# Attention weight loads and hi/lo splits done in halves, first batch's value projections moved to later slots, finer waits around the softmax

A Trainium2 kernel in raw Bass, reviewed for correctness before it was run.

## The reference

~~~python
import numpy as np
import jax
import jax.numpy as jnp
def _softmax(x, axis=-1):
    return jax.nn.softmax(x, axis=axis)
def _gelu(x):
    return jax.nn.gelu(x, approximate=True)
def _silu(x):
    return jax.nn.silu(x)
def _sigmoid(x):
    return jax.nn.sigmoid(x)
def _layernorm(x, axis=-1, eps=1e-05):
    m = jnp.mean(x, axis=axis, keepdims=True)
    v = jnp.var(x, axis=axis, keepdims=True)
    return (x - m) / jnp.sqrt(v + eps)
def _scatter_add(tgt, idx, src, axis=0):
    return tgt.at[idx].add(src)
def _segment_sum(src, seg, n):
    return jax.ops.segment_sum(src, seg, n)
kernel_name = 'mk_seq_preln_d1_jaxref_r8_1265df'
def setup_inputs(seed: int=0):
    np.random.seed(seed)
    _w = jnp.asarray
    def _L0_attn_setup():
        import jax, jax.numpy as jnp
        import numpy as np
        N_HEADS, D_MODEL, D_HEAD = (16, 128, 64)
        BATCH, SEQ = (2, 256)
        INIT_RANGE = 0.02
        IGNORE = -100000.0
        key = jax.random.key(seed)
        ks = jax.random.split(key, 5)
        x = jax.random.normal(ks[0], (BATCH, SEQ, D_MODEL), dtype=jnp.float32)
        Qs = jax.random.normal(ks[1], (N_HEADS, D_MODEL, D_HEAD), dtype=jnp.float32) * INIT_RANGE
        Ks = jax.random.normal(ks[2], (N_HEADS, D_MODEL, D_HEAD), dtype=jnp.float32) * INIT_RANGE
        Vs = jax.random.normal(ks[3], (N_HEADS, D_MODEL, D_HEAD), dtype=jnp.float32) * INIT_RANGE
        O = jax.random.normal(ks[4], (N_HEADS, D_HEAD, D_MODEL), dtype=jnp.float32) * INIT_RANGE
        Qbs = jnp.zeros((N_HEADS, D_HEAD), dtype=jnp.float32)
        Kbs = jnp.zeros((N_HEADS, D_HEAD), dtype=jnp.float32)
        Vbs = jnp.zeros((N_HEADS, D_HEAD), dtype=jnp.float32)
        Ob = jnp.zeros((D_MODEL,), dtype=jnp.float32)
        return {'normalized_resid_pre': x, 'Qs': Qs, 'Qbs': Qbs, 'Ks': Ks, 'Kbs': Kbs, 'Vs': Vs, 'Vbs': Vbs, 'O': O, 'Ob': Ob}
    _L0_attn_in = _L0_attn_setup()
    def _L0_ffn_setup():
        import jax, jax.numpy as jnp
        import numpy as np
        BLOCK = 16
        _GRID = jnp.array([0.0, 0.5, 1.0, 1.5, 2.0, 3.0, 4.0, 6.0], dtype=jnp.float32)
        _MID = jnp.array([0.25, 0.75, 1.25, 1.75, 2.5, 3.5, 5.0], dtype=jnp.float32)
        def fp4_quant_dequant(x):
            shape = x.shape
            xb = x.reshape(shape[:-1] + (shape[-1] // BLOCK, BLOCK))
            scale = jnp.max(jnp.abs(xb), axis=-1, keepdims=True) / 6.0
            scale = jnp.maximum(scale, jnp.float32(1e-12))
            xn = xb / scale
            idx = jnp.searchsorted(_MID, jnp.abs(xn))
            q = _GRID[idx] * jnp.sign(xn) * scale
            return q.reshape(shape)
        def fp4_linear(x, w):
            xq = fp4_quant_dequant(x)
            wq = fp4_quant_dequant(w)
            return jnp.einsum('bsk,nk->bsn', xq, wq)
        key = jax.random.key(seed)
        k1, k2, k3, k4 = jax.random.split(key, 4)
        H, I = (128, 352)
        x = jax.random.normal(k1, (4, 512, H), dtype=jnp.float32)
        w_gate = jax.random.normal(k2, (I, H), dtype=jnp.float32) * 0.02
        w_up = jax.random.normal(k3, (I, H), dtype=jnp.float32) * 0.02
        w_down = jax.random.normal(k4, (H, I), dtype=jnp.float32) * 0.02
        return {'x': x, 'w_gate': w_gate, 'w_up': w_up, 'w_down': w_down}
    _L0_ffn_in = _L0_ffn_setup()
    _d = {'L0_attn_normalized_resid_pre': _L0_attn_in['normalized_resid_pre'], 'L0_attn_Qs': _L0_attn_in['Qs'], 'L0_attn_Qbs': _L0_attn_in['Qbs'], 'L0_attn_Ks': _L0_attn_in['Ks'], 'L0_attn_Kbs': _L0_attn_in['Kbs'], 'L0_attn_Vs': _L0_attn_in['Vs'], 'L0_attn_Vbs': _L0_attn_in['Vbs'], 'L0_attn_O': _L0_attn_in['O'], 'L0_attn_Ob': _L0_attn_in['Ob'], 'L0_ffn_w_gate': _L0_ffn_in['w_gate'], 'L0_ffn_w_up': _L0_ffn_in['w_up'], 'L0_ffn_w_down': _L0_ffn_in['w_down']}
    _x0 = _d['L0_attn_normalized_resid_pre']
    _d['L0_attn_normalized_resid_pre'] = jax.random.normal(jax.random.fold_in(jax.random.key(seed), 1), (16, 512, 128), dtype=_x0.dtype)
    del _x0
    return _d
def reference(L0_attn_normalized_resid_pre, L0_attn_Qs, L0_attn_Qbs, L0_attn_Ks, L0_attn_Kbs, L0_attn_Vs, L0_attn_Vbs, L0_attn_O, L0_attn_Ob, L0_ffn_w_gate, L0_ffn_w_up, L0_ffn_w_down):
    def _L0_attn_ref(normalized_resid_pre, Qs, Qbs, Ks, Kbs, Vs, Vbs, O, Ob):
        import jax, jax.numpy as jnp
        import numpy as np
        N_HEADS, D_MODEL, D_HEAD = (16, 128, 64)
        BATCH, SEQ = (2, 256)
        INIT_RANGE = 0.02
        IGNORE = -100000.0
        x = normalized_resid_pre
        q = jnp.einsum('bpd,hdk->bphk', x, Qs) + Qbs
        k = jnp.einsum('bpd,hdk->bphk', x, Ks) + Kbs
        v = jnp.einsum('bpd,hdk->bphk', x, Vs) + Vbs
        scores = jnp.einsum('bqhk,bKhk->bhqK', q, k) / np.sqrt(D_HEAD).astype(np.float32)
        S = scores.shape[-1]
        causal = jnp.triu(jnp.ones((S, S), dtype=bool), k=1)
        scores = jnp.where(causal, jnp.float32(IGNORE), scores)
        attn = jax.nn.softmax(scores, axis=-1)
        z = jnp.einsum('bKhk,bhqK->bqhk', v, attn)
        out = jnp.einsum('bqhk,hkd->bqd', z, O) + Ob
        return out
    def _L0_ffn_ref(x, w_gate, w_up, w_down):
        import jax, jax.numpy as jnp
        import numpy as np
        BLOCK = 16
        _GRID = jnp.array([0.0, 0.5, 1.0, 1.5, 2.0, 3.0, 4.0, 6.0], dtype=jnp.float32)
        _MID = jnp.array([0.25, 0.75, 1.25, 1.75, 2.5, 3.5, 5.0], dtype=jnp.float32)
        def fp4_quant_dequant(x):
            shape = x.shape
            xb = x.reshape(shape[:-1] + (shape[-1] // BLOCK, BLOCK))
            scale = jnp.max(jnp.abs(xb), axis=-1, keepdims=True) / 6.0
            scale = jnp.maximum(scale, jnp.float32(1e-12))
            xn = xb / scale
            idx = jnp.searchsorted(_MID, jnp.abs(xn))
            q = _GRID[idx] * jnp.sign(xn) * scale
            return q.reshape(shape)
        def fp4_linear(x, w):
            xq = fp4_quant_dequant(x)
            wq = fp4_quant_dequant(w)
            return jnp.einsum('bsk,nk->bsn', xq, wq)
        gate = fp4_linear(x, w_gate)
        y = fp4_linear(x, w_up)
        h = jax.nn.silu(gate) * y
        return fp4_linear(h, w_down)
    x = L0_attn_normalized_resid_pre
    x = x + _L0_attn_ref(_layernorm(x, axis=-1), L0_attn_Qs, L0_attn_Qbs, L0_attn_Ks, L0_attn_Kbs, L0_attn_Vs, L0_attn_Vbs, L0_attn_O, L0_attn_Ob)
    x = x + _L0_ffn_ref(_layernorm(x, axis=-1), L0_ffn_w_gate, L0_ffn_w_up, L0_ffn_w_down)
    return x
_drawn_inputs = setup_inputs
def setup_inputs(seed=0):
    import zlib
    import numpy as np
    out = dict(_drawn_inputs(seed))
    spreads = {'L0_attn_Qbs': (0.0, 0.8),
     'L0_attn_Kbs': (0.0, 0.8),
     'L0_attn_Vbs': (0.0, 0.1),
     'L0_attn_Ob': (0.0, 0.1)}
    factors = {'L0_attn_Qs': 8.0,
     'L0_attn_Ks': 8.0,
     'L0_attn_Vs': 3.448,
     'L0_ffn_w_gate': 5.78,
     'L0_ffn_w_up': 5.667,
     'L0_ffn_w_down': 5.7}
    for name, (base, spread) in spreads.items():
        noise = np.random.default_rng([zlib.crc32(name.encode()), seed]).standard_normal(out[name].shape)
        drawn = base * np.exp(spread * noise) if base else spread * noise
        out[name] = jnp.asarray(drawn.astype(out[name].dtype))
    for name, factor in factors.items():
        out[name] = (out[name] * factor).astype(out[name].dtype)
    return out
~~~

## The kernel before

This version passed the check below.

Parts that the change does not touch are left out, as marked.

~~~python
import concourse.bass as bass
from concourse import mybir
from contextlib import ExitStack
def preln_block_kernel(nc, x, wq, bq, wk, bk, wv, bv, wo, bo, w_gate, w_up, w_down, out):
    f32, f32r, i32 = mybir.dt.float32, mybir.dt.float32r, mybir.dt.int32
    bf16 = mybir.dt.bfloat16
    ALU, ACT, AX = mybir.AluOpType, mybir.ActivationFunctionType, mybir.AxisListType
    NB, SEQ, D = x.shape
    NH, _, DH = wq.shape
    NI = w_gate.shape[0]
    P = 128
    NT = SEQ // P
    NPAIR = NH // 2
    PAIRS, DUOS = NB * NPAIR, NB * NT // 2
    ICH = [(a, min(P, NI - a)) for a in range(0, NI, P)]
    BLK = 16
    XBLK, HBLK = D // BLK, NI // BLK
    EPS, MASKED = 1e-5, -1e30
    ROUND = 1.5 * 2 ** 22
    SHRINK = 1 - 2.0 ** -22
    EXPONENT = 0x7F800000
    CHUNKS = [[(3, 0)], [(2, 0), (0, 384)], [(1, 0)]]
    CHUNK_AT = [0, 512, 1024]
    AT = {i: CHUNK_AT[c] + o for c, ch in enumerate(CHUNKS) for i, o in ch}
    PLEN = 1280
    LOAD, XSTAT, XNORM, XT, VPROJ, PROJ = 32, 31, 30, 29, 27, 21
    SCORE, PT, PV, OPROJ, RES, FIN = 20, 19, 18, 18, 12, 10
    FSTAT, FX1, FX2, FXT, FUP, FH1, FH2, FH3, FH4, FHT, FY = 9, 8, 7, 7, 6, 5, 4, 3, 2, 1, 1
    WQUANT, WT = -18, -10
# ... lines 30 to 32 left out
    with ctx:
        def sb(name, shape, dt=f32):
            return ctx.enter_context(nc.sbuf_tensor(name, shape, dt))
        def sem(name):
            return ctx.enter_context(nc.semaphore(name))
        wq_in = sb("wq_in", [P, NH, DH])
        wk_in = sb("wk_in", [P, NH, DH])
        wv_in = sb("wv_in", [P, NH, DH])
        brow = sb("brow", [3 * NPAIR, P])
        bcol = sb("bcol", [P, 3 * NPAIR])
# ... lines 43 to 49 left out
        half_pow = sb("half_pow", [P, NT])
        w_hi = [sb(f"w{n}_hi", [P, NH * DH], f32r) for n in "qkv"]
        w_lo = [sb(f"w{n}_lo", [P, NH * DH], f32r) for n in "qkv"]
        wgT = sb("wgT", [P, NI])
        wuT = sb("wuT", [P, NI])
# ... lines 55 to 60 left out
        xn = sb("xn", [P, NT, D])
        x_hi = sb("x_hi", [P, 2, SEQ], f32r)
        x_lo = sb("x_lo", [P, 2, SEQ], f32r)
        q_sb = sb("q_sb", [P, 2, SEQ])
        k_sb = sb("k_sb", [P, 2, SEQ])
        v1 = sb("v1", [P, 2, NT, NH, DH])
        sc = sb("sc", [P, 2, 2, PLEN])
        negmax = sb("negmax", [P, 2, 2, NT])
# ... lines 69 to 87 left out
        y_out = sb("y_out", [P, 2, 2, D])
        xm, xs, xr = [sb(f"xq_{k}", [P, 2, 2 * XBLK]) for k in ("max", "scale", "rec")]
        xy, xe = sb("xq_y", [P, 2, 2 * D]), sb("xq_e", [P, 2, 2 * D])
        hm, hs, hr = [sb(f"hq_{k}", [P, 2, 2 * HBLK]) for k in ("max", "scale", "rec")]
        hy, he = sb("hq_y", [P, 2, 2 * NI]), sb("hq_e", [P, 2, 2 * NI])
        bank = [ctx.enter_context(nc.psum_tensor(f"bank{i}", [P, 512], f32)) for i in range(8)]
        RING = 7
        acc = bank[7]
        passed = sem("passed")
        ld_qk, ld_b, ld_v, ld_o, ld_f = sem("ld_qk"), sem("ld_b"), sem("ld_v"), sem("ld_o"), sem("ld_f")
        consts_set = sem("consts_set")
        b_turned, b_set = sem("b_turned"), sem("b_set")
        whi_set, wlo_set = sem("whi_set"), sem("wlo_set")
        wquant, wt_done, wt_taken = sem("wquant"), sem("wt_done"), sem("wt_taken")
        x_loaded = [sem("x_loaded0"), sem("x_loaded1")]
        res_loaded = [sem("res_loaded0"), sem("res_loaded1")]
        x_stats, x_rstd, x_normed = sem("x_stats"), sem("x_rstd"), sem("x_normed")
        xt_done, xhi_done, xlo_done = sem("xt_done"), sem("xhi_done"), sem("xlo_done")
        v_done, v_taken = sem("v_done"), sem("v_taken")
        q_done, q_taken, k_done, k_taken = sem("q_done"), sem("q_taken"), sem("k_done"), sem("k_taken")
        s_done = [sem(f"s_done{c}") for c in range(3)]
        s_maxed = [[sem(f"s_maxed{c}{h}") for h in "ab"] for c in range(3)]
        exp_done = [sem(f"exp_done{c}") for c in range(3)]
        r_done = [sem(f"r_done{c}") for c in range(3)]
        p_normed = [sem(f"p_normed{c}") for c in range(3)]
        pt_done = [sem(f"pt_done{n}") for n in range(5)]
        pt_taken = [sem(f"pt_taken{n}") for n in range(5)]
        z_done, zt_taken, o_done, attn_taken = sem("z_done"), sem("zt_taken"), sem("o_done"), sem("attn_taken")
# ... lines 116 to 129 left out
        class Slot:
            def __init__(self, t):
                self.t = t
            def due(self, lead, limit, every=1, phase=0):
                n = self.t + lead - phase
                return n // every if n % every == 0 and 0 <= n // every < limit else None
            def due_duo(self, lead):
                n = self.t + lead
                if n < 4 * (DUOS - 2):
                    return self.due(lead, DUOS, 4)
                n -= 4 * (DUOS - 2)
                return DUOS - 2 + n if n < 2 else None
        def walk(do):
            for t in range(-LOAD, PAIRS):
                do(Slot(t))
        ring, bank_at = [], {}
        def take_bank(kind, k, freed, until):
            n = len(ring)
            if n >= RING:
                nc.tensor.wait_ge(*ring[n - RING])
            ring.append((freed, until))
            bank_at[kind, k] = bank[n % RING]
            return bank[n % RING]
        block = ctx.enter_context(nc.Block())
        @block.tensor
        def _(pe):
            def split3(dst, st, mv):
                nc.tensor.matmul(dst, st[0], mv[0], start=True, stop=False)
                nc.tensor.matmul(dst, st[0], mv[1], start=False, stop=False)
                return nc.tensor.matmul(dst, st[1], mv[0], start=False, stop=True)
            pe.wait_ge(consts_set, 1)
            def do(s):
                hs, ht, pj, pv, po = (s.due(v, PAIRS) for v in (SCORE, PT, PROJ, PV, OPROJ))
                vn, bx, bf = s.due(VPROJ, PAIRS), s.due(XT, NB, NPAIR), s.due(FIN, NB, NPAIR)
                fx, fu, fh, fy = (s.due_duo(v) for v in (FXT, FUP, FHT, FY))
                def biases():
                    pe.wait_ge(ld_b, 16 * 3)
                    nc.tensor.transpose(acc[:, 0:3 * NPAIR], brow[:, :], ident[0:3 * NPAIR, 0:3 * NPAIR]).then_inc(b_turned, 1)
                def ffn_weights():
                    pe.wait_ge(wquant, 2 * len(ICH) + 1)
                    for n, w in enumerate((wg_in, wu_in)):
                        to = take_bank("w", n, wt_taken, n + 1)
                        for c, (a, m) in enumerate(ICH):
                            last = nc.tensor.transpose(to[:, a:a + m], w[0:m, c, :], ident[0:m, 0:m])
                        last.then_inc(wt_done, 1)
                    to = take_bank("w", 2, wt_taken, 3)
                    for c, (a, m) in enumerate(ICH):
                        last = nc.tensor.transpose(to[0:m, P * c:P * c + P], wd_in[:, a:a + m], ident[:, :])
                    last.then_inc(wt_done, 1)
                def scores(c):
                    if hs is None:
                        return
                    if c == 0:
                        pe.wait_ge(q_taken, hs + 1)
                        pe.wait_ge(k_taken, hs + 1)
                    to = [take_bank(f"S{c}{a}", hs, s_maxed[c][a], hs + 1) for a in range(2)]
                    for i, at in CHUNKS[c]:
                        m = P * (i + 1)
                        for a in range(2):
                            rows = slice(DH * a, DH * a + DH)
                            last = nc.tensor.matmul(to[a][:, at:at + m], q_sb[rows, hs % 2, P * i:P * i + P],
                                                    k_sb[rows, hs % 2, 0:m], start=True, stop=True)
                    last.then_inc(s_done[c], 1)
                def values():
                    if pv is None:
                        return
                    if pv % NPAIR == 0:
                        pe.wait_ge(v_taken, NPAIR * (pv // NPAIR + 1))
                    to = take_bank("z", pv, zt_taken, pv + 1)
                    pe.wait_ge(pt_taken[4], pv + 1)
                    for i in (3, 2, 0, 1):
                        for j in range(i + 1):
                            for a in range(2):
                                at = AT[i] + P * j
                                last = nc.tensor.matmul(to[DH * a:DH * a + DH, P * i:P * i + P],
                                                        v1[:, pv // NPAIR % 2, j, 2 * (pv % NPAIR) + a, :],
                                                        pT[:, pv % 2, a, at:at + P],
                                                        start=(i == 3 and j == 0), stop=(i == 1 and j == i))
                    last.then_inc(z_done, 1)
                def project(n):
                    if pj is None:
                        return
                    pb, r = pj // NPAIR, pj % NPAIR
                    if r == 0:
                        pe.wait_ge(xlo_done, pb + 1)
                    if pj == 0:
                        pe.wait_ge(wlo_set, 4)
                    split3(take_bank("qk"[n], pj, (q_taken, k_taken)[n], pj + 1)[:, :],
                           [w[n][:, P * r:P * r + P] for w in (w_hi, w_lo)],
                           [v[:, pb % 2, :] for v in (x_hi, x_lo)]).then_inc((q_done, k_done)[n], 1)
                def turn(n):
                    if ht is None:
                        return
                    c = n // 2
                    pe.wait_ge(p_normed[c], ht + 1)
                    to = take_bank(f"P{n}", ht, pt_taken[n], ht + 1)
                    for a in ((n % 2,) if c < 2 else (0, 1)):
                        for i, at in CHUNKS[c]:
                            for j in range(i + 1):
                                dst = at + P * j + (256 * a if c == 2 else 0)
                                src = AT[i] + P * j
                                last = nc.tensor.transpose(to[:, dst:dst + P], sc[:, ht % 2, a, src:src + P], ident[:, :])
                    last.then_inc(pt_done[n], 1)
                def vproj():
                    if vn is None:
                        return
                    vb, c = vn // NPAIR, vn % NPAIR
                    j, n = c // 2, c % 2
                    if c == 0:
                        pe.wait_ge(xlo_done, vb + 1)
                    if vn == 0:
                        pe.wait_ge(wlo_set, 6)
                    split3(take_bank("v", vn, v_taken, vn + 1)[:, :], [v[:, vb % 2, P * j:P * j + P] for v in (x_hi, x_lo)],
                           [w[2][:, 512 * n:512 * n + 512] for w in (w_hi, w_lo)]).then_inc(v_done, 1)
                def x_turn():
                    if bx is None:
                        return
                    pe.wait_ge(x_normed, bx + 1)
                    to = take_bank("xT", bx, xlo_done, bx + 1)
                    for j in range(NT):
                        last = nc.tensor.transpose(to[:, P * j:P * j + P], xn[:, j, :], ident[:, :])
                    last.then_inc(xt_done, 1)
                def fin():
                    if bf is None:
                        return
                    pe.wait_ge(attn_taken, bf + 1)
                    to = take_bank("fin", bf, x1_done, bf + 1)
                    for j in range(NT):
                        last = nc.tensor.transpose(to[:, P * j:P * j + P], attnT[:, P * j:P * j + P], ident[:, :])
                    last.then_inc(fin_done, 1)
                def xq_turn():
                    if fx is None:
                        return
                    pe.wait_ge(xq_set, fx + 1)
                    to = take_bank("xqT", fx, xqt_taken, fx + 1)
                    for j in range(2):
                        last = nc.tensor.transpose(to[:, P * j:P * j + P], xq[:, j, :], ident[:, :])
                    last.then_inc(xqt_done, 1)
                def gate_up(j):
                    if fu is None:
                        return
                    if j == 0:
                        pe.wait_ge(xqt_taken, fu + 1)
                        if fu == 0:
                            pe.wait_ge(wt_taken, 3)
                    k = 2 * fu + j
                    nc.tensor.matmul(take_bank("gate", k, gate_taken, k + 1)[:, 0:NI], xqT[:, j, :], wgT[:, :], start=True,
                                     stop=True).then_inc(gate_done, 1)
                    nc.tensor.matmul(take_bank("up", k, h_done, k + 1)[:, 0:NI], xqT[:, j, :], wuT[:, :], start=True,
                                     stop=True).then_inc(up_done, 1)
                def hq_turn():
                    if fh is None:
                        return
                    pe.wait_ge(hq_set, fh + 1)
                    to = take_bank("hqT0", fh, ht_taken[0], fh + 1)
                    for j in range(2):
                        for c in range(2):
                            last = nc.tensor.transpose(to[:, P * (2 * j + c):P * (2 * j + c) + P], hq[:, j, P * c:P * c + P],
                                                       ident[:, :])
                    last.then_inc(ht_done[0], 1)
                    to = take_bank("hqT1", fh, ht_taken[1], fh + 1)
                    a, m = ICH[2]
                    for j in range(2):
                        last = nc.tensor.transpose(to[0:m, P * j:P * j + P], hq[:, j, a:a + m], ident[:, :])
                    last.then_inc(ht_done[1], 1)
                def down():
                    if fy is None:
                        return
                    pe.wait_ge(ht_taken[0], fy + 1)
                    pe.wait_ge(ht_taken[1], fy + 1)
                    to = take_bank("down", fy, y_done, fy + 1)
                    for j in range(2):
                        for c, (a, m) in enumerate(ICH):
                            st = hqT[:, j, c, :] if c < 2 else hqT2[0:m, j, :]
                            last = nc.tensor.matmul(to[:, D * j:D * j + D], st, wdT[0:m, c, :], start=(c == 0),
                                                    stop=(c == len(ICH) - 1))
                    last.then_inc(down_done, 1)
                def oproj():
                    if po is None:
                        return
                    pe.wait_ge(zt_taken, po + 1)
                    if po == 0:
                        pe.wait_ge(ld_o, 32)
                        pe.wait_ge(b_set, 1)
                    if po % NPAIR == 0:
                        if po // NPAIR > 0:
                            pe.wait_ge(attn_taken, po // NPAIR)
                    nc.tensor.matmul(acc[:, :], wo_sb[:, po % NPAIR, :], zT[:, po % 2, :], start=(po % NPAIR == 0),
                                     stop=(po % NPAIR == NPAIR - 1)).then_inc(o_done, 1)
                if s.t == -LOAD:
                    biases()
                if s.t == WT:
# ... lines 322 to 338 left out
                hq_turn()
                turn(4)
                down()
                oproj()
            walk(do)
        @block.sync
        def _(sp):
            sp.sem_inc(stored[0], 16)
            sp.sem_inc(stored[1], 16)
            def do(s):
                b = s.due(LOAD, NB, NPAIR)
                if b is not None:
                    src = xv[b]
                    if b > 1:
                        sp.wait_ge(x_normed, b - 1)
                    sp.sem_inc(passed, 1)
                    sp.dma_start(x_in[:, b % 2, :, :], src).then_inc(x_loaded[b % 2], 16)
                if s.t == -LOAD:
                    for dst, src in ((wq_in, wq), (wk_in, wk)):
                        sp.dma_start(dst[:, :, :], src.rearrange("h d k -> d h k")).then_inc(ld_qk, 16)
                    for n, src in enumerate((bq, bk, bv)):
                        sp.dma_start(brow[NPAIR * n:NPAIR * n + NPAIR, :],
                                     src.rearrange("(p a) k -> p (a k)", a=2)).then_inc(ld_b, 16)
                    sp.dma_start(wv_in[:, :, :], wv.rearrange("h d k -> d h k")).then_inc(ld_v, 16)
                    sp.dma_start(wo_sb[:, :, :], wo.rearrange("(p a) k d -> (a k) p d", a=2)).then_inc(ld_o, 16)
                    sp.dma_start(bo_col[:, :], bo.rearrange("(d o) -> d o", o=1)).then_inc(ld_o, 16)
                    for dst, src in ((wg_in, w_gate), (wu_in, w_up)):
                        for c, (a, m) in enumerate(ICH):
                            sp.dma_start(dst[0:m, c, :], src[a:a + m, :]).then_inc(ld_f, 16)
                    sp.dma_start(wd_in[:, :], w_down).then_inc(ld_f, 16)
                b = s.due(RES, NB, NPAIR)
                if b is not None:
                    src = xv[b]
                    if 2 * (b - 1) > 0:
                        sp.wait_ge(y_done, 2 * (b - 1))
                    sp.sem_inc(passed, 1)
                    sp.dma_start(x1[:, b % 2, :, :], src).then_inc(res_loaded[b % 2], 16)
                f = s.due_duo(FY)
                if f is not None:
                    dst = ov[f]
                    sp.wait_ge(y_done, f + 1)
                    sp.sem_inc(passed, 1)
                    sp.dma_start(dst, y_out[:, f % 2, :, :]).then_inc(stored[f % 2], 16)
            walk(do)
            sp.wait_ge(stored[0], 16 * (DUOS // 2 + 1))
            sp.wait_ge(stored[1], 16 * (DUOS // 2 + 1))
        @block.gpsimd
        def _(pool):
# ... lines 387 to 396 left out
            def do(s):
                b, f, h = s.due(XSTAT, NB, NPAIR), s.due_duo(FSTAT), s.due(SCORE, PAIRS)
                def x_root():
                    if b is None:
# ... lines 401 to 424 left out
                x_root()
                normalise(0)
                normalise(1)
                f_root()
                normalise(2)
            walk(do)
        @block.scalar
        def _(act):
            def do(s):
                if s.t == -LOAD:
                    for n, w in enumerate((wq_in, wk_in, wv_in)):
                        act.wait_ge(ld_qk if n < 2 else ld_v, 16 * 2 if n < 2 else 16)
                        for g in range(2):
                            nc.scalar.activation(w_hi[n][:, 512 * g:512 * g + 512].rearrange("p (h k) -> p h k", k=DH),
                                                 w[:, NH // 2 * g:NH // 2 * (g + 1), :], ACT.Copy).then_inc(whi_set, 1)
                    act.wait_ge(b_turned, 1)
                    nc.scalar.activation(bcol[:, 0:NPAIR], acc[:, 0:NPAIR], ACT.Copy, scale=DH ** -0.5)
                    nc.scalar.activation(bcol[:, NPAIR:3 * NPAIR], acc[:, NPAIR:3 * NPAIR], ACT.Copy).then_inc(b_set, 1)
                if s.t == WT:
                    for n, dst in enumerate((wgT, wuT)):
                        act.wait_ge(wt_done, n + 1)
                        nc.scalar.activation(dst[:, :], bank_at["w", n][:, 0:NI], ACT.Copy).then_inc(wt_taken, 1)
                    act.wait_ge(wt_done, 3)
                    for c, (a, m) in enumerate(ICH):
                        last = nc.scalar.activation(wdT[0:m, c, :], bank_at["w", 2][0:m, P * c:P * c + P], ACT.Copy)
                    last.then_inc(wt_taken, 1)
                he, ht, pv, vn = s.due(SCORE, PAIRS), s.due(PT, PAIRS), s.due(PV, PAIRS), s.due(VPROJ, PAIRS)
                bx, bo = s.due(XT, NB, NPAIR), s.due(FIN + 1, NB, NPAIR)
                fx, fu, fh = s.due_duo(FXT), s.due_duo(FUP), s.due_duo(FHT)
                def exp(c, a):
                    if he is None:
                        return
                    act.wait_ge(s_maxed[c][a], he + 1)
                    for i, _ in CHUNKS[c]:
                        p = sc[:, he % 2, a, AT[i]:AT[i] + P * (i + 1)]
                        last = nc.scalar.activation(p, p, ACT.Exp, scale=-1.0, bias=negmax[:, he % 2, a, i:i + 1],
                                                    accum_out=rsum[:, he % 2, a, i:i + 1])
                    if a == 1:
                        last.then_inc(exp_done[c], 1)
                def take_probs(n):
                    if ht is None:
                        return
                    if n == 0:
                        if ht > 1:
                            act.wait_ge(z_done, ht - 1)
                    act.wait_ge(pt_done[n], ht + 1)
                    src = bank_at[f"P{n}", ht]
                    if n < 4:
                        at = CHUNK_AT[n // 2]
                        nc.scalar.activation(pT[:, ht % 2, n % 2, at:at + 512], src[:, :], ACT.Copy).then_inc(pt_taken[n], 1)
                    else:
                        nc.scalar.activation(pT[:, ht % 2, :, CHUNK_AT[2]:PLEN],
                                             src[:, :].rearrange("p (a m) -> p a m", a=2), ACT.Copy).then_inc(pt_taken[n], 1)
                def take_z():
                    if pv is None:
                        return
                    act.wait_ge(z_done, pv + 1)
                    if pv > 1:
                        act.wait_ge(o_done, pv - 1)
                    if pv == 0:
                        act.wait_ge(b_set, 1)
                    r = 2 * NPAIR + pv % NPAIR
                    nc.scalar.activation(zT[:, pv % 2, :], bank_at["z", pv][:, :], ACT.Identity,
                                         bias=bcol[:, r:r + 1]).then_inc(zt_taken, 1)
                def take_v():
                    if vn is None:
                        return
                    vb, c = vn // NPAIR, vn % NPAIR
                    act.wait_ge(v_done, vn + 1)
                    if c == 0:
                        if NPAIR * (vb - 1) > 0:
                            act.wait_ge(z_done, NPAIR * (vb - 1))
                    j, n = c // 2, c % 2
                    nc.scalar.activation(v1[:, vb % 2, j, NH // 2 * n:NH // 2 * (n + 1), :],
                                         bank_at["v", vn][:, :].rearrange("p (h k) -> p h k", k=DH),
                                         ACT.Copy).then_inc(v_taken, 1)
                def take_x():
                    if bx is None:
                        return
                    act.wait_ge(xt_done, bx + 1)
                    if NPAIR * (bx - 1) > 0:
                        act.wait_ge(k_done, NPAIR * (bx - 1))
                    nc.scalar.activation(x_hi[:, bx % 2, :], bank_at["xT", bx][:, :], ACT.Copy).then_inc(xhi_done, 1)
                def take_attn():
                    if bo is None:
                        return
                    act.wait_ge(o_done, NPAIR * (bo + 1))
                    if bo > 0:
                        act.wait_ge(fin_done, bo)
                    nc.scalar.activation(attnT[:, :], acc[:, :], ACT.Identity, bias=bo_col[:, 0:1]).then_inc(attn_taken, 1)
                def take_xq():
                    if fx is None:
                        return
                    act.wait_ge(xqt_done, fx + 1)
                    if 2 * fx > 0:
                        act.wait_ge(up_done, 2 * fx)
                    nc.scalar.activation(xqT[:, :, :], bank_at["xqT", fx][:, 0:2 * P].rearrange("p (j m) -> p j m", j=2),
                                         ACT.Copy).then_inc(xqt_taken, 1)
                def tanh(j):
                    if fu is None:
                        return
                    k = 2 * fu + j
                    act.wait_ge(gate_done, k + 1)
                    if k > 1:
                        act.wait_ge(gate_taken, k - 1)
                    nc.scalar.activation(th[:, j, :], bank_at["gate", k][:, 0:NI], ACT.Tanh, scale=0.5).then_inc(tanh_done, 1)
                def take_hq():
                    if fh is None:
                        return
                    act.wait_ge(ht_done[0], fh + 1)
                    if fh > 0:
                        act.wait_ge(down_done, fh)
                    nc.scalar.activation(hqT[:, :, :, :], bank_at["hqT0", fh][:, :].rearrange("p (j c m) -> p j c m", j=2, c=2),
                                         ACT.Copy).then_inc(ht_taken[0], 1)
                    act.wait_ge(ht_done[1], fh + 1)
                    m = ICH[2][1]
                    nc.scalar.activation(hqT2[0:m, :, :], bank_at["hqT1", fh][0:m, 0:2 * P].rearrange("p (j m) -> p j m", j=2),
                                         ACT.Copy).then_inc(ht_taken[1], 1)
                exp(0, 0)
                exp(0, 1)
# ... lines 545 to 563 left out
        def _(dve):
# ... lines 565 to 568 left out
            def weight_fp4(w, m, nb):
                n = nb * BLK
                y, e = hy[0:m, 0, 0:n], he[0:m, 0, 0:n]
                nc.vector.tensor_reduce(hm[0:m, 0, 0:nb], blocks(w), AX.X, ALU.max, apply_absolute_value=True)
                dve.drain()
# ... lines 574 to 584 left out
                nc.vector.scalar_tensor_tensor(y, e, ROUND, y, ALU.mult, ALU.add)
                dve.drain()
                nc.vector.scalar_tensor_tensor(y, e, -ROUND, y, ALU.mult, ALU.add)
                dve.drain()
                nc.vector.tensor_tensor(blocks(w), blocks(y), over_block(hs[0:m, 0, 0:nb], m, nb),
                                        ALU.mult).then_inc(wquant, 1)
            pieces = [(m, w[0:m, c, :], XBLK) for w in (wg_in, wu_in) for c, (a, m) in enumerate(ICH)]
            pieces.append((P, wd_in[:, :], HBLK))
            def do(s):
                if s.t == -LOAD:
                    for n, w in enumerate((wq_in, wk_in, wv_in)):
                        for g in range(2):
                            dve.wait_ge(whi_set, 2 * n + g + 1)
                            nc.vector.tensor_tensor(w_lo[n][:, 512 * g:512 * g + 512].rearrange("p (h k) -> p h k", k=DH),
                                                    w[:, NH // 2 * g:NH // 2 * (g + 1), :],
                                                    w_hi[n][:, 512 * g:512 * g + 512].bitcast(f32).rearrange(
                                                        "p (h k) -> p h k", k=DH),
                                                    ALU.subtract).then_inc(wlo_set, 1)
                if 0 <= s.t - WQUANT < len(pieces):
                    m, w, nb = pieces[s.t - WQUANT]
                    dve.wait_ge(ld_f, 16 * len(pieces))
                    dve.drain()
                    weight_fp4(w, m, nb)
                h, pj = s.due(SCORE, PAIRS), s.due(PROJ, PAIRS)
                b1, b2, bx, bf = (s.due(v, NB, NPAIR) for v in (XSTAT, XNORM, XT, FIN))
                fs, fa, fb, fu = s.due_duo(FSTAT), s.due_duo(FX1), s.due_duo(FX2), s.due_duo(FUP)
                h1, h2, h3, h4, fy = (s.due_duo(v) for v in (FH1, FH2, FH3, FH4, FY))
                def rows_of(f):
                    return x1[:, f // 2 % 2, 2 * (f % 2):2 * (f % 2) + 2, :]
                def row_max(c, a):
                    if h is None:
                        return
                    if a == 0:
                        if h > 1:
                            dve.wait_ge(pt_done[min(2 * c + 1, 4)], h - 1)
                    dve.wait_ge(s_done[c], h + 1)
                    dve.sem_inc(passed, 1)
                    for i, at in CHUNKS[c]:
                        m = P * (i + 1)
                        last = nc.vector.tensor_tensor_reduce(
                            out=sc[:, h % 2, a, AT[i]:AT[i] + m], in0=bank_at[f"S{c}{a}", h][:, at:at + m],
                            in1=mask[:, SEQ - m:SEQ], scale=-1.0, scalar=3e38, op0=ALU.add, op1=ALU.min,
                            accum_out=negmax[:, h % 2, a, i:i + 1])
                    last.then_inc(s_maxed[c][a], 1)
                def invert(c):
                    if h is None:
                        return
                    dve.wait_ge(exp_done[c], h + 1)
                    tiles = (slice(3, 4), slice(0, 3, 2), slice(1, 2))[c]
                    nc.vector.reciprocal(rinv[:, h % 2, :, tiles], rsum[:, h % 2, :, tiles]).then_inc(r_done[c], 1)
                def queries():
                    if pj is None:
                        return
                    r = pj % NPAIR
                    if pj == 0:
                        dve.wait_ge(b_set, 1)
                    if pj > 1:
                        dve.wait_ge(s_done[2], pj - 1)
                    dve.wait_ge(q_done, pj + 1)
                    nc.vector.tensor_scalar(q_sb[:, pj % 2, :], bank_at["q", pj][:, :], DH ** -0.5, bcol[:, r:r + 1],
                                            ALU.mult, ALU.add).then_inc(q_taken, 1)
                def keys():
                    if pj is None:
                        return
                    r = NPAIR + pj % NPAIR
                    dve.wait_ge(k_done, pj + 1)
                    nc.vector.tensor_scalar(k_sb[:, pj % 2, :], bank_at["k", pj][:, :], bcol[:, r:r + 1], None,
                                            ALU.add).then_inc(k_taken, 1)
                def x_stat():
# ... lines 654 to 662 left out
                def x_norm():
# ... lines 664 to 668 left out
                    for j in range(NT):
                        last = nc.vector.tensor_scalar(xn[:, j, :], x_in[:, b2 % 2, j, :], xmv[:, j, 0:1], xrstd[:, j:j + 1],
                                                       ALU.subtract, ALU.mult)
                    last.then_inc(x_normed, 1)
                def x_low():
                    if bx is None:
                        return
                    dve.wait_ge(xhi_done, bx + 1)
                    nc.vector.tensor_tensor(x_lo[:, bx % 2, :], bank_at["xT", bx][:, :], x_hi[:, bx % 2, :].bitcast(f32),
                                            ALU.subtract).then_inc(xlo_done, 1)
                def residual():
                    if bf is None:
                        return
                    dve.wait_ge(fin_done, bf + 1)
                    dve.wait_ge(res_loaded[bf % 2], 16 * (bf // 2 + 1))
                    nc.vector.tensor_tensor(x1[:, bf % 2, :, :], bank_at["fin", bf][:, :].rearrange("p (j d) -> p j d", d=D),
                                            x1[:, bf % 2, :, :], ALU.add).then_inc(x1_done, 1)
                def f_stats1():
                    if fs is None:
# ... lines 688 to 701 left out
                def f_norm():
# ... lines 703 to 705 left out
                    for j in range(2):
                        last = nc.vector.tensor_scalar(fn[:, fa % 2, P * j:P * j + P], rows_of(fa)[:, j, :],
                                                       fmv[:, fa % 2, j, 0:1], frstd[:, fa % 2, j:j + 1],
                                                       ALU.subtract, ALU.mult)
                    last.then_inc(f_normed, 1)
                def xq1():
# ... lines 712 to 772 left out
                def swiglu2(j):
# ... lines 774 to 778 left out
                    nc.vector.scalar_tensor_tensor(hh[:, fu % 2, NI * j:NI * j + NI], ha[:, j, :], 0.5,
                                                   bank_at["up", k][:, 0:NI], ALU.mult, ALU.mult).then_inc(h_done, 1)
                def hq1():
                    if h1 is None:
# ... lines 783 to 810 left out
                def hq6():
                    if h2 is None:
                        return
                    dve.wait_ge(hq_exp, h2 + 1)
                    nc.vector.tensor_scalar(he[:, h2 % 2, :], he[:, h2 % 2, :], 1.0, None, ALU.max).then_inc(hq_step, 1)
                def hq7():
                    if h3 is None:
# ... lines 818 to 884 left out
_INS = ['L0_attn_normalized_resid_pre', 'L0_attn_Qs', 'L0_attn_Qbs', 'L0_attn_Ks', 'L0_attn_Kbs', 'L0_attn_Vs',
        'L0_attn_Vbs', 'L0_attn_O', 'L0_attn_Ob', 'L0_ffn_w_gate', 'L0_ffn_w_up', 'L0_ffn_w_down']
def kernel(**inputs):
# ... lines 888 to 893 left out
    for name in _INS:
        a = _np.ascontiguousarray(inputs[name])
        arrays[f"in_{name}"] = a
        args.append(nc.dram_tensor(f"in_{name}", a.shape, _mybir.dt.from_np(a.dtype), kind="ExternalInput").ap())
    shape = inputs[_INS[0]].shape
    args.append(nc.dram_tensor("out_x", shape, _mybir.dt.float32, kind="ExternalOutput").ap())
# ... lines 900 to 902 left out
~~~

## The change

The change shortens the start of the kernel. Q, K and V weights are loaded in halves on their own semaphores, and only the first halves of Q and K are split into high and low parts before the first projection. The remaining splits come later, and the first batch's eight value projections move to the two slots just before they are needed, four per slot, through a shared helper `due_values`. In the softmax, the row maximum of chunks 0 and 1 waits only for the transposes of its own head, and each head's exponential signals separately.

~~~diff
--- before.py
+++ after.py
@@ -93,9 +93,10 @@
         bank = [ctx.enter_context(nc.psum_tensor(f"bank{i}", [P, 512], f32)) for i in range(8)]
         RING = 7
         acc = bank[7]
         passed = sem("passed")
-        ld_qk, ld_b, ld_v, ld_o, ld_f = sem("ld_qk"), sem("ld_b"), sem("ld_v"), sem("ld_o"), sem("ld_f")
+        ld_b, ld_o, ld_f = sem("ld_b"), sem("ld_o"), sem("ld_f")
+        ld_q, ld_k, ld_v = ([sem(f"ld_{n}{g}") for g in range(2)] for n in "qkv")
         consts_set = sem("consts_set")
         b_turned, b_set = sem("b_turned"), sem("b_set")
         whi_set, wlo_set = sem("whi_set"), sem("wlo_set")
         wquant, wt_done, wt_taken = sem("wquant"), sem("wt_done"), sem("wt_taken")
@@ -141,8 +142,13 @@
                 return DUOS - 2 + n if n < 2 else None
         def walk(do):
             for t in range(-LOAD, PAIRS):
                 do(Slot(t))
+        def due_values(s):
+            if s.t in (-SCORE, 1 - SCORE):
+                return range(4 * (s.t + SCORE), 4 * (s.t + SCORE) + 4)
+            n = s.t + VPROJ
+            return range(n, n + 1) if NPAIR <= n < PAIRS else range(0)
         ring, bank_at = [], {}
         def take_bank(kind, k, freed, until):
             n = len(ring)
             if n >= RING:
@@ -159,9 +165,9 @@
                 return nc.tensor.matmul(dst, st[1], mv[0], start=False, stop=True)
             pe.wait_ge(consts_set, 1)
             def do(s):
                 hs, ht, pj, pv, po = (s.due(v, PAIRS) for v in (SCORE, PT, PROJ, PV, OPROJ))
-                vn, bx, bf = s.due(VPROJ, PAIRS), s.due(XT, NB, NPAIR), s.due(FIN, NB, NPAIR)
+                bx, bf = s.due(XT, NB, NPAIR), s.due(FIN, NB, NPAIR)
                 fx, fu, fh, fy = (s.due_duo(v) for v in (FXT, FUP, FHT, FY))
                 def biases():
                     pe.wait_ge(ld_b, 16 * 3)
                     nc.tensor.transpose(acc[:, 0:3 * NPAIR], brow[:, :], ident[0:3 * NPAIR, 0:3 * NPAIR]).then_inc(b_turned, 1)
@@ -211,10 +217,10 @@
                         return
                     pb, r = pj // NPAIR, pj % NPAIR
                     if r == 0:
                         pe.wait_ge(xlo_done, pb + 1)
-                    if pj == 0:
-                        pe.wait_ge(wlo_set, 4)
+                    if pj in (0, NPAIR // 2):
+                        pe.wait_ge(wlo_set, 2 if pj == 0 else 6)
                     split3(take_bank("qk"[n], pj, (q_taken, k_taken)[n], pj + 1)[:, :],
                            [w[n][:, P * r:P * r + P] for w in (w_hi, w_lo)],
                            [v[:, pb % 2, :] for v in (x_hi, x_lo)]).then_inc((q_done, k_done)[n], 1)
                 def turn(n):
@@ -230,18 +236,18 @@
                                 src = AT[i] + P * j
                                 last = nc.tensor.transpose(to[:, dst:dst + P], sc[:, ht % 2, a, src:src + P], ident[:, :])
                     last.then_inc(pt_done[n], 1)
                 def vproj():
-                    if vn is None:
-                        return
-                    vb, c = vn // NPAIR, vn % NPAIR
-                    j, n = c // 2, c % 2
-                    if c == 0:
-                        pe.wait_ge(xlo_done, vb + 1)
-                    if vn == 0:
-                        pe.wait_ge(wlo_set, 6)
-                    split3(take_bank("v", vn, v_taken, vn + 1)[:, :], [v[:, vb % 2, P * j:P * j + P] for v in (x_hi, x_lo)],
-                           [w[2][:, 512 * n:512 * n + 512] for w in (w_hi, w_lo)]).then_inc(v_done, 1)
+                    for vn in due_values(s):
+                        vb, c = vn // NPAIR, vn % NPAIR
+                        j, n = c // 2, c % 2
+                        if c == 0:
+                            pe.wait_ge(xlo_done, vb + 1)
+                        if vn == 0:
+                            pe.wait_ge(wlo_set, 4)
+                        split3(take_bank("v", vn, v_taken, vn + 1)[:, :],
+                               [v[:, vb % 2, P * j:P * j + P] for v in (x_hi, x_lo)],
+                               [w[2][:, 512 * n:512 * n + 512] for w in (w_hi, w_lo)]).then_inc(v_done, 1)
                 def x_turn():
                     if bx is None:
                         return
                     pe.wait_ge(x_normed, bx + 1)
@@ -344,8 +350,11 @@
         @block.sync
         def _(sp):
             sp.sem_inc(stored[0], 16)
             sp.sem_inc(stored[1], 16)
+            def load_half(dst, src, g, done):
+                half = slice(NH // 2 * g, NH // 2 * (g + 1))
+                sp.dma_start(dst[:, half, :], src[half].rearrange("h d k -> d h k")).then_inc(done[g], 16)
             def do(s):
                 b = s.due(LOAD, NB, NPAIR)
                 if b is not None:
                     src = xv[b]
@@ -353,14 +362,17 @@
                         sp.wait_ge(x_normed, b - 1)
                     sp.sem_inc(passed, 1)
                     sp.dma_start(x_in[:, b % 2, :, :], src).then_inc(x_loaded[b % 2], 16)
                 if s.t == -LOAD:
-                    for dst, src in ((wq_in, wq), (wk_in, wk)):
-                        sp.dma_start(dst[:, :, :], src.rearrange("h d k -> d h k")).then_inc(ld_qk, 16)
+                    load_half(wq_in, wq, 0, ld_q)
+                    load_half(wk_in, wk, 0, ld_k)
                     for n, src in enumerate((bq, bk, bv)):
                         sp.dma_start(brow[NPAIR * n:NPAIR * n + NPAIR, :],
                                      src.rearrange("(p a) k -> p (a k)", a=2)).then_inc(ld_b, 16)
-                    sp.dma_start(wv_in[:, :, :], wv.rearrange("h d k -> d h k")).then_inc(ld_v, 16)
+                    for g in range(2):
+                        load_half(wv_in, wv, g, ld_v)
+                    load_half(wq_in, wq, 1, ld_q)
+                    load_half(wk_in, wk, 1, ld_k)
                     sp.dma_start(wo_sb[:, :, :], wo.rearrange("(p a) k d -> (a k) p d", a=2)).then_inc(ld_o, 16)
                     sp.dma_start(bo_col[:, :], bo.rearrange("(d o) -> d o", o=1)).then_inc(ld_o, 16)
                     for dst, src in ((wg_in, w_gate), (wu_in, w_up)):
                         for c, (a, m) in enumerate(ICH):
@@ -430,26 +442,33 @@
             walk(do)
         @block.scalar
         def _(act):
             def do(s):
+                def keep_high(n, g):
+                    act.wait_ge((ld_q, ld_k, ld_v)[n][g], 16)
+                    nc.scalar.activation(w_hi[n][:, 512 * g:512 * g + 512].rearrange("p (h k) -> p h k", k=DH),
+                                         (wq_in, wk_in, wv_in)[n][:, NH // 2 * g:NH // 2 * (g + 1), :],
+                                         ACT.Copy).then_inc(whi_set, 1)
                 if s.t == -LOAD:
-                    for n, w in enumerate((wq_in, wk_in, wv_in)):
-                        act.wait_ge(ld_qk if n < 2 else ld_v, 16 * 2 if n < 2 else 16)
-                        for g in range(2):
-                            nc.scalar.activation(w_hi[n][:, 512 * g:512 * g + 512].rearrange("p (h k) -> p h k", k=DH),
-                                                 w[:, NH // 2 * g:NH // 2 * (g + 1), :], ACT.Copy).then_inc(whi_set, 1)
+                    keep_high(0, 0)
+                    keep_high(1, 0)
                     act.wait_ge(b_turned, 1)
                     nc.scalar.activation(bcol[:, 0:NPAIR], acc[:, 0:NPAIR], ACT.Copy, scale=DH ** -0.5)
                     nc.scalar.activation(bcol[:, NPAIR:3 * NPAIR], acc[:, NPAIR:3 * NPAIR], ACT.Copy).then_inc(b_set, 1)
+                if s.t == -PROJ:
+                    for g in range(2):
+                        keep_high(2, g)
+                    for n in range(2):
+                        keep_high(n, 1)
                 if s.t == WT:
                     for n, dst in enumerate((wgT, wuT)):
                         act.wait_ge(wt_done, n + 1)
                         nc.scalar.activation(dst[:, :], bank_at["w", n][:, 0:NI], ACT.Copy).then_inc(wt_taken, 1)
                     act.wait_ge(wt_done, 3)
                     for c, (a, m) in enumerate(ICH):
                         last = nc.scalar.activation(wdT[0:m, c, :], bank_at["w", 2][0:m, P * c:P * c + P], ACT.Copy)
                     last.then_inc(wt_taken, 1)
-                he, ht, pv, vn = s.due(SCORE, PAIRS), s.due(PT, PAIRS), s.due(PV, PAIRS), s.due(VPROJ, PAIRS)
+                he, ht, pv = s.due(SCORE, PAIRS), s.due(PT, PAIRS), s.due(PV, PAIRS)
                 bx, bo = s.due(XT, NB, NPAIR), s.due(FIN + 1, NB, NPAIR)
                 fx, fu, fh = s.due_duo(FXT), s.due_duo(FUP), s.due_duo(FHT)
                 def exp(c, a):
                     if he is None:
@@ -458,10 +477,9 @@
                     for i, _ in CHUNKS[c]:
                         p = sc[:, he % 2, a, AT[i]:AT[i] + P * (i + 1)]
                         last = nc.scalar.activation(p, p, ACT.Exp, scale=-1.0, bias=negmax[:, he % 2, a, i:i + 1],
                                                     accum_out=rsum[:, he % 2, a, i:i + 1])
-                    if a == 1:
-                        last.then_inc(exp_done[c], 1)
+                    last.then_inc(exp_done[c], 1)
                 def take_probs(n):
                     if ht is None:
                         return
                     if n == 0:
@@ -486,19 +504,17 @@
                     r = 2 * NPAIR + pv % NPAIR
                     nc.scalar.activation(zT[:, pv % 2, :], bank_at["z", pv][:, :], ACT.Identity,
                                          bias=bcol[:, r:r + 1]).then_inc(zt_taken, 1)
                 def take_v():
-                    if vn is None:
-                        return
-                    vb, c = vn // NPAIR, vn % NPAIR
-                    act.wait_ge(v_done, vn + 1)
-                    if c == 0:
-                        if NPAIR * (vb - 1) > 0:
+                    for vn in due_values(s):
+                        vb, c = vn // NPAIR, vn % NPAIR
+                        act.wait_ge(v_done, vn + 1)
+                        if c == 0 and vb > 1:
                             act.wait_ge(z_done, NPAIR * (vb - 1))
-                    j, n = c // 2, c % 2
-                    nc.scalar.activation(v1[:, vb % 2, j, NH // 2 * n:NH // 2 * (n + 1), :],
-                                         bank_at["v", vn][:, :].rearrange("p (h k) -> p h k", k=DH),
-                                         ACT.Copy).then_inc(v_taken, 1)
+                        j, n = c // 2, c % 2
+                        nc.scalar.activation(v1[:, vb % 2, j, NH // 2 * n:NH // 2 * (n + 1), :],
+                                             bank_at["v", vn][:, :].rearrange("p (h k) -> p h k", k=DH),
+                                             ACT.Copy).then_inc(v_taken, 1)
                 def take_x():
                     if bx is None:
                         return
                     act.wait_ge(xt_done, bx + 1)
@@ -590,17 +606,22 @@
                                         ALU.mult).then_inc(wquant, 1)
             pieces = [(m, w[0:m, c, :], XBLK) for w in (wg_in, wu_in) for c, (a, m) in enumerate(ICH)]
             pieces.append((P, wd_in[:, :], HBLK))
             def do(s):
-                if s.t == -LOAD:
-                    for n, w in enumerate((wq_in, wk_in, wv_in)):
-                        for g in range(2):
-                            dve.wait_ge(whi_set, 2 * n + g + 1)
-                            nc.vector.tensor_tensor(w_lo[n][:, 512 * g:512 * g + 512].rearrange("p (h k) -> p h k", k=DH),
-                                                    w[:, NH // 2 * g:NH // 2 * (g + 1), :],
-                                                    w_hi[n][:, 512 * g:512 * g + 512].bitcast(f32).rearrange(
-                                                        "p (h k) -> p h k", k=DH),
-                                                    ALU.subtract).then_inc(wlo_set, 1)
+                def keep_low(n, g, k):
+                    dve.wait_ge(whi_set, k)
+                    nc.vector.tensor_tensor(w_lo[n][:, 512 * g:512 * g + 512].rearrange("p (h k) -> p h k", k=DH),
+                                            (wq_in, wk_in, wv_in)[n][:, NH // 2 * g:NH // 2 * (g + 1), :],
+                                            w_hi[n][:, 512 * g:512 * g + 512].bitcast(f32).rearrange("p (h k) -> p h k", k=DH),
+                                            ALU.subtract).then_inc(wlo_set, 1)
+                if s.t == -XNORM:
+                    keep_low(0, 0, 1)
+                    keep_low(1, 0, 2)
+                if s.t == 1 - PROJ:
+                    for g in range(2):
+                        keep_low(2, g, 3 + g)
+                    for n in range(2):
+                        keep_low(n, 1, 5 + n)
                 if 0 <= s.t - WQUANT < len(pieces):
                     m, w, nb = pieces[s.t - WQUANT]
                     dve.wait_ge(ld_f, 16 * len(pieces))
                     dve.drain()
@@ -613,11 +634,10 @@
                     return x1[:, f // 2 % 2, 2 * (f % 2):2 * (f % 2) + 2, :]
                 def row_max(c, a):
                     if h is None:
                         return
-                    if a == 0:
-                        if h > 1:
-                            dve.wait_ge(pt_done[min(2 * c + 1, 4)], h - 1)
+                    if h > 1:
+                        dve.wait_ge(pt_done[min(2 * c + a, 4)], h - 1)
                     dve.wait_ge(s_done[c], h + 1)
                     dve.sem_inc(passed, 1)
                     for i, at in CHUNKS[c]:
                         m = P * (i + 1)
@@ -628,9 +648,9 @@
                     last.then_inc(s_maxed[c][a], 1)
                 def invert(c):
                     if h is None:
                         return
-                    dve.wait_ge(exp_done[c], h + 1)
+                    dve.wait_ge(exp_done[c], 2 * (h + 1))
                     tiles = (slice(3, 4), slice(0, 3, 2), slice(1, 2))[c]
                     nc.vector.reciprocal(rinv[:, h % 2, :, tiles], rsum[:, h % 2, :, tiles]).then_inc(r_done[c], 1)
                 def queries():
                     if pj is None:
~~~

## The check

The check is the build for the chip, then a run in the instruction-level simulator with its race detector on. The run must end, and the outputs must be finite and agree with the reference within bounds. The ways it can end:

A. it passes
B. a data race: two accesses to the same memory (SBUF, PSUM or DRAM) that nothing orders, a PSUM bank conflict among them
C. a semaphore race: a wait that different increments can meet, or an increment or clear that is not ordered with a wait and can change what the wait sees
D. deadlock or hang: instructions wait on each other for ever, whether the build finds the cycle, the simulator stops, or the run times out
E. NaN or inf turns up in an output or on the way
F. wrong values: finite, but they differ from the reference by more than the check allows
G. a read of memory that was never written or still holds another tile's data, or an access out of bounds
H. the build refuses the kernel: no space, an operand or instruction that the hardware rules do not allow, or a check of the builder such as low-precision accumulation
I. the chip stops the program with an error

## The review, before the run

**Value-projection schedule (least trusted).** Before, `vn = s.due(VPROJ, PAIRS)` with VPROJ = 27 gave every n from 0 to 127 exactly once, with n = t + 27. `due_values` has two branches, and their slots must not overlap.
- The first branch takes t in `(-SCORE, 1 - SCORE)`, that is -20 and -19, and returns 0..3 and 4..7.
- The second returns n = t + 27 when `NPAIR <= n < PAIRS`, so n = 8 belongs to t = 8 - 27 = -19.
- Slot -19 has already returned `range(4, 8)`, and slot -18 gives n = 9. Index 8 is never issued.

PE and ACT use the same helper, so both skip it. Both still count by index:
- PE at t = -18 runs vn = 9, and `v_done` reaches 9 (indices 0..7 and 9).
- ACT `take_v` for vn = 9 executes `act.wait_ge(v_done, vn + 1)`, which needs 10. Only PE's vn = 10, in slot -17, can supply that.
- PE registered the bank of vn = 9 with `take_bank("v", vn, v_taken, vn + 1)`, so its reuse waits for `v_taken` >= 10. `v_taken` is stuck at 8.
- One slot takes 15 banks here: six S, five P, q, k, z, v. Fourteen lie between vn = 9 and vn = 10, and RING is 7. The seventh take after vn = 9 therefore blocks PE before it reaches vn = 10.

ACT waits for PE and PE waits for ACT, whatever order the omitted slot bodies use. Even without the ring, `v_done` ends at 127 while vn = 127 needs 128. `values()` for the last batch likewise needs `v_taken` >= 128.

The missing index would also leave `v1[:, 1, 0, 0:8, :]` unwritten. Its first reader is pv = 8 at t = -10, which is after the block.

**Weight halves.** Each of the six semaphores gets one 16 from one DMA, and `keep_high` waits for 16 on the matching one. Safe.

**whi_set order.** ACT produces q0, k0, v0, v1, q1, k1 as 1..6. `keep_low` waits 1, 2, then 3, 4, then 5, 6, in the same order. Safe.

**wlo_set.** DVE produces the same order.
- Project 0..3 reads columns 0..511 and waits for 2.
- Project 4 waits for 6.
- vn = 0 waits for 4, which covers both V halves.

DVE reaches the late group at slot -20. Everything it needs before that comes from PE's slot -21 or earlier, so this adds no cycle.

**x_hi/x_lo reuse.** Batch 0's value projections now run at -20 and -19. The overwrite for batch 2 waits for `k_done` >= 8, which comes from slot -14 of the in-order PE stream. Safe.

**v1 reuse.** `c == 0 and vb > 1` is the same condition as the old `NPAIR * (vb - 1) > 0`. Safe.

**row_max.** `pt_done[min(2 * c + a, 4)]` names turns 0 and 1 for chunk 0, 2 and 3 for chunk 1, and 4 for both heads of chunk 2. Each turn n = 2c + a of chunks 0 and 1 reads only head a, and turn 4 reads both heads of chunk 2, so the overwritten `sc` region is free. The old `negmax` values were consumed before the transposes, through `p_normed`. Safe.

**exp_done.** There are now two increments per pair and chunk, both from ACT in order, and `invert` waits for `2 * (h + 1)`. Safe.

**Numerics and build.** Shapes, dtypes and the hi/lo arithmetic are unchanged, and the half slices match the 512-column halves. Every changed semaphore has a single producer or a single DMA, so no wait can be met by a different source.

Chances: A 2%, B 1.5%, C 1%, D 93%, E 0.5%, F 0.5%, G 1%, H 0.4%, I 0.1%.

Forecast: D

## The result

The version deadlocked.

~~~text
DeadlockException: Deadlock detected!
simulate(): machine quiescent with 19 timeline(s) still parked — deadlock:
  core 0 I-11860: parked on SemWait { wait: SyncWait { sync_type: semaphore, id: 202, ant_name: Some("y_done"), wait_mode: sem_ge_imm, wait_value: Some(1), wait_reg: None }, receive_overhead_ns: 0 }
  core 0 I-12100: parked on SemWait { wait: SyncWait { sync_type: semaphore, id: 146, ant_name: Some("r_done0"), wait_mode: sem_ge_imm, wait_value: Some(4), wait_reg: None }, receive_overhead_ns: 8 }
  core 0 I-14178: parked on SemWait { wait: SyncWait { sync_type: semaphore, id: 128, ant_name: Some("v_done"), wait_mode: sem_ge_imm, wait_value: Some(10), wait_reg: None }, receive_overhead_ns: 8 }
  core 0 I-14180: parked on DeviceAcquire { device: Engine { engine: Activation, component: WAIT_STAGE }, role: OTHER, parts: DeviceParts { mask: 65535, mode: 0 } }
  core 0 I-14182: parked on DeviceAcquire { device: Engine { engine: Activation, component: WAIT_STAGE }, role: OTHER, parts: DeviceParts { mask: 65535, mode: 0 } }
  core 0 I-14184: parked on DeviceAcquire { device: Engine { engine: Activation, component: WAIT_STAGE }, role: OTHER, parts: DeviceParts { mask: 65535, mode: 0 } }
  core 0 I-14186: parked on DeviceAcquire { device: Engine { engine: Activation, component: WAIT_STAGE }, role: OTHER, parts: DeviceParts { mask: 65535, mode: 0 } }
  core 0 I-14188: parked on DeviceAcquire { device: Engine { engine: Activation, component: WAIT_STAGE }, role: OTHER, parts: DeviceParts { mask: 65535, mode: 0 } }
  core 0 I-14189: parked on DeviceAcquire { device: Engine { engine: Activation, component: WAIT_STAGE }, role: OTHER, parts: DeviceParts { mask: 65535, mode: 0 } }
  core 0 I-14191: parked on DeviceAcquire { device: Engine { engine: Activation, component: WAIT_STAGE }, role: OTHER, parts: DeviceParts { mask: 65535, mode: 0 } }
  core 0 I-14193: parked on DeviceAcquire { device: Engine { engine: Activation, component: ISSUE_QUEUE }, role: OTHER, parts: DeviceParts { mask: 65535, mode: 0 } }
  core 0 I-14193: parked on DeviceAcquire { device: Engine { engine: Activation, component: SEQ }, role: OTHER, parts: DeviceParts { mask: 65535, mode: 0 } }
  core 0 I-18699: parked on SemWait { wait: SyncWait { sync_type: semaphore, id: 143, ant_name: Some("exp_done0"), wait_mode: sem_ge_imm, wait_value: Some(8), wait_reg: None }, receive_overhead_ns: 7 }
  core 0 I-18702: parked on DeviceAcquire { device: Engine { engine: DVE, component: WAIT_STAGE }, role: OTHER, parts: DeviceParts { mask: 65535, mode: 0 } }
[cut]
~~~

## The repair

A later version passed the same check. Against the failing version:

~~~diff
--- before.py
+++ after.py
@@ -138,22 +138,20 @@
                 n = self.t + lead
                 if n < 4 * (DUOS - 2):
                     return self.due(lead, DUOS, 4)
                 n -= 4 * (DUOS - 2)
                 return DUOS - 2 + n if n < 2 else None
         def walk(do):
             for t in range(-LOAD, PAIRS):
                 do(Slot(t))
         def due_values(s):
-            if s.t in (-SCORE, 1 - SCORE):
-                return range(4 * (s.t + SCORE), 4 * (s.t + SCORE) + 4)
-            n = s.t + VPROJ
-            return range(n, n + 1) if NPAIR <= n < PAIRS else range(0)
+            n, m = s.t + VPROJ, 4 * (s.t + SCORE)
+            return [*range(m, m + 4)] * (0 <= m < NPAIR) + [n] * (NPAIR <= n < PAIRS)
         ring, bank_at = [], {}
         def take_bank(kind, k, freed, until):
             n = len(ring)
             if n >= RING:
                 nc.tensor.wait_ge(*ring[n - RING])
             ring.append((freed, until))
             bank_at[kind, k] = bank[n % RING]
             return bank[n % RING]
         block = ctx.enter_context(nc.Block())
~~~

## Why

**The fault.** It is in `due_values`, which gives PE's `vproj` and ACT's `take_v` their indices:

- `if s.t in (-SCORE, 1 - SCORE):` returns early. With `SCORE` = 20, slot -20 gives 0..3 and slot -19 gives 4..7.
- `n = s.t + VPROJ` serves every later index. With `VPROJ` = 27, `n` = 8 belongs to slot -19.

Slot -19 has already returned `range(4, 8)`, and slot -18 gives 9. Index 8 is never issued, but every count is still taken from the index.

**How the message arises.**

1. After slot -19, PE has raised `v_done` to 8 and ACT has raised `v_taken` to 8.
2. In slot -18 PE runs `vn` = 9, and `v_done` becomes 9.
3. In slot -18 ACT runs `act.wait_ge(v_done, vn + 1)` with `vn` = 9. This is the printed park on `v_done` with value 10.
4. The next increment of `v_done` is PE's `vproj` for `vn` = 10, in slot -17.
5. PE registered the bank of `vn` = 9 with `take_bank("v", vn, v_taken, vn + 1)`, so it is reused only at `v_taken` >= 10. With `RING = 7`, the seventh take after it issues that wait. A slot here takes 15 banks (six S, five P, q, k, z, v), so 14 takes lie between the two value projections. The wait therefore stands in PE's stream before `vn` = 10.
6. `v_taken` is 8. ACT's take of `vn` = 9 would raise it only to 9, and it stands behind the blocked wait.

ACT in slot -18 thus waits for PE's slot -17 projection. PE, at the latest at that seventh take, waits for ACT.

**The other printed parks follow.**

- `exp_done0` at 8 is `2 * (h + 1)` with `h` = 3, DVE's `invert(0)` in slot -17. It needs ACT's `exp(0, 0)` and `exp(0, 1)` of slot -17, which come after the blocked `take_v`. The value is 6, from pairs 0 to 2.
- `r_done0` at 4 is the reciprocal for `h` = 3, which DVE issues after that wait.
- `y_done` at 1 is `sp.wait_ge(y_done, f + 1)` with `f` = 0. SP's other `y_done` wait, in the residual load, asks for at least 2, and PE's ring wait from `take_bank("down", fy, y_done, fy + 1)` cannot come before slot -1, which PE does not reach. SP had run ahead to slot -1.
- The other Activation lines are instructions queued behind the engine's wait stage.

**The repair.** It changes only the body of `due_values`. It returns `[*range(m, m + 4)] * (0 <= m < NPAIR) + [n] * (NPAIR <= n < PAIRS)`, with `m = 4 * (s.t + SCORE)`. Slot -20 gives 0..3, because `n` = 7 is below `NPAIR`. Slot -19 gives 4, 5, 6, 7, 8. Slot -18 gives 9, and so on to 127 in slot 100.

Each index is issued once and in order on both engines, so `v_done` and `v_taken` match their indices again. This is a cure: the lost projection is now computed. Merely lowering the waits would have left `v1[:, 1, 0, 0:8, :]` unwritten (not run).

The halved loads, the moved splits, the per-head `row_max` wait and the doubled `exp_done` count are untouched by the repair, and that version passed. They had no part in the hang.

**Not settled.** The report is cut after 14 lines of 19, and no PE wait is among those printed. Parts of the slot bodies are left out. PE may have stopped on an earlier ring wait that also depends on ACT. The seventh take is the latest place at which it could have been held.

## On a chip

The same waits would be in the instruction streams on a chip, so the kernel should hang until the execute times out (not run). This rests on the code and on the Trainium skill's page on debugging hangs, which names an unsatisfiable set of semaphore waits as a cause of kernel-level hangs.

## The review in hindsight

The review was right in letter and cause. The deciding step was to test whether the two branches of `due_values` claim the same slot: "n = 8 belongs to t = 8 - 27 = -19", a slot that had "already returned `range(4, 8)`". From there it named the wait ACT would stop on, `v_done` needing 10 at `vn` = 9, and the report prints exactly that.

It also closed the loop instead of stopping at a missing index. By counting 15 takes per slot against `RING` = 7 it showed that PE could not reach `vn` = 10. That separates a hang from a read of unwritten `v1` data, whose first reader comes later. PE's stopping place is not printed, so that half rests on the code. The remaining changes it called safe are all kept in the version that passed.

## What to carry to other kernels

When a regular schedule is replaced by a burst followed by the old formula, list the indices for the slots on both sides of the seam. An early return can swallow an index that the later formula assigns to the same slot. Check that each index is issued exactly once and in order, because waits written as index + 1 assume it. A helper shared by producer and consumer keeps the two in step with each other but makes both skip any index it leaves out.
